# Gated expert mixture with residual, then indexed matrix step with residual

A Trainium2 kernel in raw Bass, and a series of changes to it. Each change is traced through the code, then its result is given.

The kernel adds eight routed experts and one shared expert to x, then adds a per-batch matrix chosen by `step` applied to the sum. TensorE forms gate, up and down products from operands split into a high and a low part, in units of one 128-column chunk of one four-batch tile. ScalarE applies Silu and rounds, VectorE multiplies, splits and scales by `coef`, and GpSimd splits weights and accumulates into `acc`. The eight PSUM banks are two `g_bank`, four `u_bank` and two `o_bank`, reused by unit or group number. During the last of the 144 units and after them the summed tiles are turned, multiplied by `T_plus`, copied to `res` and stored, and explicit semaphore counts order every hand-over between engines.

## The reference

~~~python
import numpy as np
import jax
import jax.numpy as jnp
def _softmax(x, axis=-1):
    return jax.nn.softmax(x, axis=axis)
def _gelu(x):
    return jax.nn.gelu(x, approximate=True)
def _silu(x):
    return jax.nn.silu(x)
def _sigmoid(x):
    return jax.nn.sigmoid(x)
def _layernorm(x, axis=-1, eps=1e-05):
    m = jnp.mean(x, axis=axis, keepdims=True)
    v = jnp.var(x, axis=axis, keepdims=True)
    return (x - m) / jnp.sqrt(v + eps)
def _scatter_add(tgt, idx, src, axis=0):
    return tgt.at[idx].add(src)
def _segment_sum(src, seg, n):
    return jax.ops.segment_sum(src, seg, n)
kernel_name = 'mk_cond_resid_d2_seqx_r8_de8ce0'
def setup_inputs(seed: int=0):
    np.random.seed(seed)
    _w = jnp.asarray
    def _rec_inputs():
        import jax
        import jax.numpy as jnp
        _rk = jax.random.key(seed)
        x = -0.0005207 + 1.001 * jax.random.normal(jax.random.fold_in(_rk, 1), (16, 128, 128), jnp.float32)
        _lenS = 128 - jax.random.randint(jax.random.fold_in(_rk, 7), (16,), 0, max(1, 128 // 4) + 1, jnp.int32)
        _lenS2 = 128 - jax.random.randint(jax.random.fold_in(_rk, 8), (16,), 0, max(1, 128 // 4) + 1, jnp.int32)
        fside_Bx8_0 = jax.random.uniform(jax.random.fold_in(_rk, 11), (16, 8), jnp.float32, 0.0, 0.556406)
        condB_sharedgateprob = jax.random.uniform(jax.random.fold_in(_rk, 12), (16,), jnp.float32, 0.0, 0.794948)
        itok_B_1_98 = jax.random.randint(jax.random.fold_in(_rk, 13), (16,), 1, 99, jnp.int32)
        return (x, fside_Bx8_0, condB_sharedgateprob, itok_B_1_98)
    x, fside_Bx8_0, condB_sharedgateprob, itok_B_1_98 = _rec_inputs()
    def _L0_cond_setup():
        import jax, jax.numpy as jnp
        import numpy as np
        E, B, S, D, F = (8, 2, 128, 128, 512)
        key = jax.random.key(seed)
        ks = jax.random.split(key, 9)
        sc_d = 1.0 / np.sqrt(D)
        sc_f = 1.0 / np.sqrt(F)
        hidden_states = jax.random.normal(ks[0], (B, S, D), dtype=jnp.float32)
        gating_probs = jax.nn.softmax(jax.random.normal(ks[1], (B, E), dtype=jnp.float32), axis=-1)
        shared_gate_prob = jax.nn.sigmoid(jax.random.normal(ks[2], (B, 1), dtype=jnp.float32))
        Wg = jax.random.normal(ks[3], (E, D, F), dtype=jnp.float32) * sc_d
        Wu = jax.random.normal(ks[4], (E, D, F), dtype=jnp.float32) * sc_d
        Wd = jax.random.normal(ks[5], (E, F, D), dtype=jnp.float32) * sc_f
        Sg = jax.random.normal(ks[6], (D, F), dtype=jnp.float32) * sc_d
        Su = jax.random.normal(ks[7], (D, F), dtype=jnp.float32) * sc_d
        Sd = jax.random.normal(ks[8], (F, D), dtype=jnp.float32) * sc_f
        return {'hidden_states': hidden_states, 'gating_probs': gating_probs, 'shared_gate_prob': shared_gate_prob, 'Wg': Wg, 'Wu': Wu, 'Wd': Wd, 'Sg': Sg, 'Su': Su, 'Sd': Sd}
    _L0_cond_all = _L0_cond_setup()
    _L0_cond_in = {k: v for k, v in _L0_cond_all.items() if k in ('Wg', 'Wu', 'Wd', 'Sg', 'Su', 'Sd')}
    del _L0_cond_all
    def _L1_cond_setup():
        import jax, jax.numpy as jnp
        import numpy as np
        B = 128
        D = 128
        K = 100
        key = jax.random.key(seed)
        kx, kt, ks = jax.random.split(key, 3)
        x = jax.random.normal(kx, (B, D, D), dtype=jnp.float32)
        T = jax.random.normal(kt, (K, D, D), dtype=jnp.float32)
        fwd_steps = jax.random.randint(ks, (B,), 1, K + 1, dtype=jnp.int64)
        return {'x': x, 'fwd_steps': fwd_steps, 'T': T}
    _L1_cond_all = _L1_cond_setup()
    _L1_cond_in = {k: v for k, v in _L1_cond_all.items() if k in ('T',)}
    del _L1_cond_all
    return {'x': x, 'fside_Bx8_0': fside_Bx8_0, 'condB_sharedgateprob': condB_sharedgateprob, 'itok_B_1_98': itok_B_1_98, 'L0_cond_Wg': _L0_cond_in['Wg'], 'L0_cond_Wu': _L0_cond_in['Wu'], 'L0_cond_Wd': _L0_cond_in['Wd'], 'L0_cond_Sg': _L0_cond_in['Sg'], 'L0_cond_Su': _L0_cond_in['Su'], 'L0_cond_Sd': _L0_cond_in['Sd'], 'L1_cond_T': _L1_cond_in['T']}
def reference(x, fside_Bx8_0, condB_sharedgateprob, itok_B_1_98, L0_cond_Wg, L0_cond_Wu, L0_cond_Wd, L0_cond_Sg, L0_cond_Su, L0_cond_Sd, L1_cond_T):
    import jax
    import jax.numpy as jnp
    def _L0_cond_ref(hidden_states, gating_probs, shared_gate_prob, Wg, Wu, Wd, Sg, Su, Sd):
        import jax, jax.numpy as jnp
        import numpy as np
        E, B, S, D, F = (8, 2, 128, 128, 512)
        h = hidden_states
        g = jnp.einsum('bsd,edf->ebsf', h, Wg)
        u = jnp.einsum('bsd,edf->ebsf', h, Wu)
        expert_outs = jnp.einsum('ebsf,efd->ebsd', jax.nn.silu(g) * u, Wd)
        expert_output = jnp.einsum('be,ebsd->bsd', gating_probs, expert_outs)
        shared = jnp.einsum('bsf,fd->bsd', jax.nn.silu(h @ Sg) * (h @ Su), Sd)
        sg = shared_gate_prob[:, :, None]
        return (1.0 - sg) * expert_output + sg * shared
    def _L1_cond_ref(x, fwd_steps, T):
        import jax, jax.numpy as jnp
        import numpy as np
        B = 128
        D = 128
        K = 100
        Tb = T[fwd_steps - 1]
        return jnp.einsum('bij,bjk->bik', Tb, x)
    x = x + _L0_cond_ref(x, fside_Bx8_0, condB_sharedgateprob[:, None], L0_cond_Wg, L0_cond_Wu, L0_cond_Wd, L0_cond_Sg, L0_cond_Su, L0_cond_Sd)
    x = x + _L1_cond_ref(x, itok_B_1_98, L1_cond_T)
    return x
_drawn_inputs = setup_inputs
def setup_inputs(seed=0):
    import zlib
    import numpy as np
    out = dict(_drawn_inputs(seed))
    spreads = {}
    factors = {}
    for name, (base, spread) in spreads.items():
        noise = np.random.default_rng([zlib.crc32(name.encode()), seed]).standard_normal(out[name].shape)
        drawn = base * np.exp(spread * noise) if base else spread * noise
        out[name] = jnp.asarray(drawn.astype(out[name].dtype))
    for name, factor in factors.items():
        out[name] = (out[name] * factor).astype(out[name].dtype)
    return out
~~~

## The kernel

This version passes the check below.

~~~python
from contextlib import ExitStack
import concourse.bass as bass
from concourse import mybir
P = 128
F32 = mybir.dt.float32
F32R = mybir.dt.float32r
ALU = mybir.AluOpType
ACT = mybir.ActivationFunctionType
def moe_then_step_kernel(
    nc: bass.Bass,
    xT: bass.AP,
    side: bass.AP,
    step: bass.AP,
    W_gu0: bass.AP,
    W_gu1: bass.AP,
    W_gu: bass.AP,
    W_d0: bass.AP,
    W_all: bass.AP,
    TT: bass.AP,
    z: bass.AP,
    out: bass.AP,
):
    S, B, D = out.shape
    E = W_all.shape[0]
    NC = W_all.shape[2]
    K = TT.shape[0]
    assert S == P and D == P
    BT = 4
    NT = B // BT
    W = BT * S
    U = NT * NC
    N_LOOP = (E - 2) * U
    LATE = N_LOOP + U
    N = LATE + 2 * U
    HR = 4
    LAG = 2
    PEEL_ACT = 6
    PEEL_DVE = 5
    EARLY = 3
    assert NC == 4 and NT == 4 and E % 2 == 0
    groups = [(E - 2, t) for t in range(NT)]
    groups += [(E - 1, t) for t in range(NT - 1)] + [(E, t) for t in range(NT - 1)]
    groups += [(E - 1, NT - 1), (E, NT - 1)]
    def place(k):
        return k // U % 2, k % U // NC, k % NC
    def late_place(n):
        e, t = groups[(n - N_LOOP) // NC]
        return e % 2, t, n % NC
    with ExitStack() as ctx:
        def sb(name, shape, dt=F32):
            return ctx.enter_context(nc.sbuf_tensor(name, shape, dt))
        def sem(name):
            return ctx.enter_context(nc.semaphore(name))
        zero = sb("zero", [P, P])
        x_hi = sb("x_hi", [P, NT, W], F32R)
        x_lo = sb("x_lo", [P, NT, W], F32R)
        w_raw = sb("w_raw", [P, 2, NC, 3, P])
        w_hi = sb("w_hi", [P, 2, NC, 3, P], F32R)
        w_lo = sb("w_lo", [P, 2, NC, 3, P], F32R)
        silu_g = sb("silu_g", [P, 2, W])
        h_hi = sb("h_hi", [P, HR, W], F32R)
        h_lo = sb("h_lo", [P, HR, W], F32R)
        scaled = sb("scaled", [P, 2, W])
        acc = sb("acc", [P, NT, W])
        yT = sb("yT", [P, NT, W])
        yB = sb("yB", [P, NT - 1, W])
        y = sb("y", [P, B, D])
        res = sb("res", [P, B, D])
        T_plus = sb("T_plus", [P, B, P])
        ident = sb("ident", [P, P])
        side_b = sb("side_b", [P, (E + 1) * B])
        rest_b = sb("rest_b", [P, B])
        coef = sb("coef", [P, (E + 1) * B])
        silu_0 = sb("silu_0", [P, 1])
        g_bank = [ctx.enter_context(nc.psum_tensor(f"g_bank{i}", [P, W], F32)) for i in range(2)]
        u_bank = [ctx.enter_context(nc.psum_tensor(f"u_bank{i}", [P, W], F32)) for i in range(HR)]
        o_bank = [ctx.enter_context(nc.psum_tensor(f"o_bank{i}", [P, W], F32)) for i in range(2)]
        x_in = [sem(f"x_in{i}") for i in range(3)]
        wc0_in = [sem(f"wc0_in{i}") for i in range(3)]
        wd0_in = sem("wd0_in")
        w_in = [sem(f"w_in{s}") for s in range(2)]
        c_in = sem("c_in")
        T_in = sem("T_in")
        yB_done = sem("yB_done")
        z_out = sem("z_out")
        y_in = [sem(f"y_in{t}") for t in range(NT - 1)]
        late_done = sem("late_done")
        zero_done = sem("zero_done")
        ident_done = sem("ident_done")
        coef_step = sem("coef_step")
        x_rounded = sem("x_rounded")
        w0_rounded = sem("w0_rounded")
        w_rounded = sem("w_rounded")
        w_ready = sem("w_ready")
        g_done = sem("g_done")
        g_read = sem("g_read")
        u_done = sem("u_done")
        h_done = sem("h_done")
        h_rounded = sem("h_rounded")
        split_done = sem("split_done")
        o_done = sem("o_done")
        scaled_done = sem("scaled_done")
        acc_done = sem("acc_done")
        T_done = sem("T_done")
        yT_done = sem("yT_done")
        y_turned = sem("y_turned")
        y_done = sem("y_done")
        r_done = sem("r_done")
        res_done = sem("res_done")
        stored = sem("stored")
        parts = [(t * BT, BT) for t in range(NT - 1)] + [((NT - 1) * BT + b, 1) for b in range(BT)]
        last_part = len(parts) - 1
        parts_of = [[i for i, (b, _) in enumerate(parts) if b // BT == t] for t in range(NT)]
        def part_bank(i):
            b, nb = parts[i]
            return [o_bank[0], g_bank[0], o_bank[0]][i] if nb == BT else u_bank[b % BT]
        MOVED = NT - 1
        SUM = [LATE + NC * (NT + t) + LAG for t in range(MOVED)]
        SUM_BANK = [o_bank[(len(groups) - 1 - d) % 2] for d in (4, 3, 2, 0)]
        SCALE_LAST = LATE + 2 * U - LAG
        STEP_0 = LATE + 24
        COPY_0 = LATE + 25
        Q = 32
        block = ctx.enter_context(nc.Block())
        @block.sync
        def _(sp):
            def load_expert(slot, e):
                sp.dma_start(w_raw[:, slot, :, :, :], W_all[e, :, :, :, :].rearrange("a p c m f -> (a p) c m f")).then_inc(w_in[slot], 16)
            def load_x(t0, t1, s):
                sp.dma_start(acc[:, t0:t1, :], xT[t0:t1, :, :].rearrange("t p w -> p t w")).then_inc(s, 16)
            load_x(0, 1, x_in[0])
            sp.dma_start(w_raw[:, 0, 0, 0:2, :], W_gu0[:, :, :]).then_inc(wc0_in[0], 16)
            sp.dma_start(w_raw[:, 0, 1, 0:2, :], W_gu1[:, :, :]).then_inc(wc0_in[1], 16)
            sp.dma_start(w_raw[:, 0, 2:NC, 0:2, :], W_gu[:, :, :, :]).then_inc(wc0_in[2], 16)
            sp.dma_start(w_raw[:, 0, :, 2, :], W_d0[:, :, :]).then_inc(wd0_in, 16)
            load_x(1, 2, x_in[1])
            sp.dma_start(side_b[:, :], side).then_inc(c_in, 16)
            load_x(2, NT, x_in[2])
            load_expert(1, slice(0, 1))
            sp.wait_ge(split_done, EARLY)
            with sp.Fori(1, E // 2) as pair:
                for slot in range(2):
                    sp.wait_ge(w_ready, 2 * NC * pair + NC * (slot - 1))
                    load_expert(slot, bass.ds(2 * pair + slot - 1, 1))
            with sp.Fori(0, B) as b:
                which = sp.value_load(step[bass.ds(b, 1)].rearrange("(a n) -> a n", a=1), min_val=1, max_val=K)
                sp.dma_start(T_plus[:, bass.ds(b, 1), :], TT[bass.ds(which - 1, 1), :, :].rearrange("n j i -> j n i")).then_inc(T_in, 16)
            sp.wait_ge(w_ready, NC * (E - 1))
            load_expert(0, slice(E - 1, E))
            for t in range(MOVED):
                sp.wait_ge(yB_done, t + 1)
                sp.dma_start(z[t, :, :, :].rearrange("b p f -> p b f"),
                             yB[:, t, :].rearrange("p (b f) -> p b f", b=BT)).then_inc(z_out, 16)
                sp.wait_ge(z_out, 16 * (t + 1))
                for q in range(P // Q):
                    sp.dma_start(y[q * Q:(q + 1) * Q, t * BT:(t + 1) * BT, :].rearrange("p b (i c) -> p (b i) c", c=Q),
                                 z[t, :, :, q * Q:(q + 1) * Q].rearrange("b (i p) c -> p (b i) c", p=Q)).then_inc(y_in[t], 16)
            def store(first, last):
                b0, b1 = parts[first][0], parts[last][0] + parts[last][1]
                sp.dma_start(out[:, b0:b1, :], res[:, b0:b1, :]).then_inc(stored, 16)
            sp.wait_ge(res_done, 1)
            store(0, 0)
            sp.wait_ge(late_done, 1)
            store(1, 1)
            for first, last in [(NT - 2, NT - 2), (NT - 1, NT), (NT + 1, NT + 2)]:
                sp.wait_ge(res_done, last)
                store(first, last)
            sp.wait_ge(stored, 16 * (NT + 1))
        @block.gpsimd
        def _(pool):
            nc.gpsimd.memset(ident[:, :], 0.0).then_inc(ident_done, 1)
            pool.wait_ge(ident_done, 1)
            nc.gpsimd.affine_select(out=ident[:, :], in_=ident[:, :], compare_op=ALU.not_equal, fill=1.0, base=0,
                                    pattern=[[-1, P]], channel_multiplier=1).then_inc(ident_done, 1)
            def low_part(slot, c, m):
                return nc.gpsimd.tensor_tensor(w_lo[:, slot, c, m, :], w_raw[:, slot, c, m, :],
                                               w_hi[:, slot, c, m, :].bitcast(F32), ALU.subtract)
            def split_chunk(slot, c, count):
                nc.gpsimd.tensor_copy(w_hi[:, slot, c, :, :], w_raw[:, slot, c, :, :]).then_inc(w_rounded, 1)
                pool.wait_ge(w_rounded, count + 1)
                low_part(slot, c, slice(0, 3)).then_inc(w_ready, 1)
            pool.wait_ge(w0_rounded, 2)
            low_part(0, 0, slice(0, 2)).then_inc(w_ready, 1)
            pool.wait_ge(split_done, EARLY)
            low_part(0, 2, slice(0, 2)).then_inc(w_ready, 1)
            pool.wait_ge(w0_rounded, 4)
            low_part(0, slice(0, NC), 2).then_inc(w_ready, 1)
            low_part(0, 3, slice(0, 2)).then_inc(w_ready, 1)
            def split_x(t):
                pool.wait_ge(x_rounded, t + 1)
                nc.gpsimd.tensor_tensor(x_lo[:, t, :], acc[:, t, :], x_hi[:, t, :].bitcast(F32),
                                        ALU.subtract).then_inc(acc_done, 1)
            split_x(1)
            pool.wait_ge(c_in, 16)
            share_b = side_b[:, E * B:(E + 1) * B]
            nc.gpsimd.tensor_scalar(rest_b[:, :], share_b, -1.0, 1.0, ALU.mult, ALU.add).then_inc(coef_step, 1)
            nc.gpsimd.tensor_copy(coef[:, E * B:(E + 1) * B], share_b).then_inc(coef_step, 1)
            pool.wait_ge(coef_step, 2)
            nc.gpsimd.tensor_tensor(coef[:, 0:E * B].rearrange("p (e b) -> p e b", b=B),
                                    side_b[:, 0:E * B].rearrange("p (e b) -> p e b", b=B),
                                    rest_b[:, :].unsqueeze(1).to_broadcast([P, E, B]), ALU.mult).then_inc(coef_step, 1)
            for t in range(2, NT):
                split_x(t)
            def add_group(group, t):
                pool.wait_ge(acc_done, group + NT - 1)
                pool.wait_ge(scaled_done, group + 1)
                nc.gpsimd.tensor_tensor(acc[:, t, :], acc[:, t, :], scaled[:, t % 2, :], ALU.add).then_inc(acc_done, 1)
            def add_and_split(e, par, t):
                slot = (par + 1) % 2
                if t == 0:
                    pool.wait_ge(w_in[slot], 8 * e + 16)
                add_group(NT * (e + par) + t, t)
                if t < 2:
                    for c in (2 * t, 2 * t + 1):
                        split_chunk(slot, c, NC * (e + par) + c)
            with pool.Fori(0, E - 2, 2) as e:
                for par in range(2):
                    for t in range(NT):
                        add_and_split(e, par, t)
            for t in range(NT):
                add_and_split(E - 2, 0, t)
            for t in range(NT - 1):
                add_and_split(E - 2, 1, t)
            def add_unit(t):
                tile = slice(t * BT, (t + 1) * BT)
                nc.gpsimd.tensor_tensor(T_plus[:, tile, :], T_plus[:, tile, :],
                                        ident[:, :].unsqueeze(1).to_broadcast([P, BT, P]), ALU.add).then_inc(T_done, 1)
            pool.wait_ge(T_in, 16 * B)
            for t in range(NT):
                add_unit(t)
            add_group(E * NT - 1, NT - 1)
        @block.scalar
        def _(act):
            def silu(n, k):
                act.wait_ge(g_done, n + 1)
                nc.scalar.activation(silu_g[:, k % 2, :], g_bank[k % 2][:, :], ACT.Silu).then_inc(g_read, 1)
            def round_h(n, k):
                act.wait_ge(h_done, n + 1)
                nc.scalar.activation(h_hi[:, k % HR, :], u_bank[k % HR][:, :], ACT.Copy).then_inc(h_rounded, 1)
            def copy_y(i):
                b, nb = parts[i]
                act.wait_ge(y_turned, i - NT + 2)
                nc.scalar.activation(y[:, b:b + nb, :], part_bank(i)[:, 0:nb * D].rearrange("p (b d) -> p b d", b=nb),
                                     ACT.Copy).then_inc(y_done, 1)
            def round_x(t):
                act.wait_ge(x_in[min(t, 2)], 16)
                nc.scalar.activation(x_hi[:, t, :], acc[:, t, :], ACT.Copy).then_inc(x_rounded, 1)
            def round_w0(c, m):
                nc.scalar.activation(w_hi[:, 0, c, m, :], w_raw[:, 0, c, m, :], ACT.Copy).then_inc(w0_rounded, 1)
            act.wait_ge(zero_done, 1)
            nc.scalar.activation(silu_0[:, :], zero[:, 0:1], ACT.Silu)
            act.wait_ge(wc0_in[0], 16)
            for m in range(2):
                round_w0(0, m)
            act.wait_ge(wc0_in[1], 16)
            round_w0(1, slice(0, 2))
            silu(0, 0)
            act.wait_ge(wd0_in, 16)
            round_w0(slice(0, NC), 2)
            silu(1, 1)
            round_h(0, 0)
            round_x(1)
            for n in range(2, PEEL_ACT):
                silu(n, n)
                round_h(n - 1, n - 1)
                if n >= PEEL_ACT - 2:
                    round_x(NT - PEEL_ACT + n)
            with act.Fori(0, N - U, U) as n0:
                for k in range(PEEL_ACT, U + PEEL_ACT):
                    silu(n0 + k, k)
                    round_h(n0 + k - 1, k - 1)
            for n in range(N - U + PEEL_ACT, N + 1):
                if n < N:
                    silu(n, n)
                round_h(n - 1, n - 1)
            late = slice(BT, 2 * BT)
            act.wait_ge(r_done, 2)
            nc.scalar.activation(res[:, late, :], part_bank(1)[:, :].rearrange("p (b d) -> p b d", b=BT), ACT.Copy).then_inc(late_done, 1)
            for i in range(NT - 1, len(parts)):
                copy_y(i)
        @block.vector
        def _(dve):
            def make_h(n, k):
                dve.wait_ge(g_read, n + 1)
                dve.wait_ge(u_done, n + 1)
                nc.vector.tensor_tensor(u_bank[k % HR][:, :], u_bank[k % HR][:, :], silu_g[:, k % 2, :],
                                        ALU.mult).then_inc(h_done, 1)
            def split_h(n, k):
                dve.wait_ge(h_rounded, n + 1)
                nc.vector.tensor_tensor(h_lo[:, k % HR, :], u_bank[k % HR][:, :], h_hi[:, k % HR, :].bitcast(F32),
                                        ALU.subtract).then_inc(split_done, 1)
            def scale_group(m, t, done, bank):
                dve.wait_ge(o_done, done)
                dve.wait_ge(acc_done, m + NT - 2)
                nc.vector.tensor_tensor(scaled[:, t % 2, :].rearrange("p (b s) -> p b s", b=BT),
                                        bank[:, :].rearrange("p (b s) -> p b s", b=BT),
                                        coef[:, bass.ds(m * BT, BT)].unsqueeze(2).to_broadcast([P, BT, S]),
                                        ALU.mult).then_inc(scaled_done, 1)
            def add_shared(b):
                t, j = divmod(b, BT)
                s = slice(j * S, (j + 1) * S)
                nc.vector.scalar_tensor_tensor(out=yT[:, t, s], in0=SUM_BANK[t][:, s], scalar=coef[:, E * B + b:E * B + b + 1],
                                               in1=acc[:, t, s], op0=ALU.mult, op1=ALU.add).then_inc(yT_done, 1)
            def copy_result(i):
                b, nb = parts[i]
                dve.wait_ge(r_done, i + 1)
                nc.vector.tensor_copy(res[:, b:b + nb, :], part_bank(i)[:, 0:nb * D].rearrange("p (b d) -> p b d", b=nb))\
                    .then_inc(res_done, 1)
            nc.vector.memset(zero[:, :], 0.0).then_inc(zero_done, 1)
            dve.wait_ge(x_in[0], 16)
            nc.vector.tensor_copy(x_hi[:, 0, :], acc[:, 0, :]).then_inc(x_rounded, 1)
            dve.wait_ge(x_rounded, 1)
            nc.vector.tensor_tensor(x_lo[:, 0, :], acc[:, 0, :], x_hi[:, 0, :].bitcast(F32), ALU.subtract).then_inc(split_done, 1)
            dve.wait_ge(w0_rounded, 3)
            nc.vector.tensor_tensor(w_lo[:, 0, 1, 0:2, :], w_raw[:, 0, 1, 0:2, :], w_hi[:, 0, 1, 0:2, :].bitcast(F32),
                                    ALU.subtract).then_inc(split_done, 1)
            dve.wait_ge(wc0_in[2], 16)
            nc.vector.tensor_copy(w_hi[:, 0, 2:NC, 0:2, :], w_raw[:, 0, 2:NC, 0:2, :]).then_inc(split_done, 1)
            make_h(0, 0)
            make_h(1, 1)
            split_h(0, 0)
            for n in range(2, PEEL_DVE):
                make_h(n, n)
                split_h(n - 1, n - 1)
            with dve.Fori(0, (E - 1) * NT, NT) as m0:
                for k in range(PEEL_DVE, U + PEEL_DVE):
                    if k == NC + LAG:
                        dve.wait_ge(coef_step, 3)
                    if k in range(NC + LAG, U + PEEL_DVE, NC):
                        t = (k - NC - LAG) // NC
                        scale_group(m0 + t, t, m0 + t + 1, o_bank[t % 2])
                    make_h(m0 * NC + k, k)
                    split_h(m0 * NC + k - 1, k - 1)
            for n in range(LATE + PEEL_DVE, N + 1):
                if n in range(LATE + NC + LAG, SUM[0], NC):
                    t = (n - LATE - NC - LAG) // NC
                    scale_group((E - 1) * NT + t, t, (E - 1) * NT + t + 1, o_bank[t % 2])
                if n == SCALE_LAST:
                    scale_group(E * NT - 1, NT - 1, (E + 1) * NT - 1, o_bank[0])
                if n in SUM:
                    t = SUM.index(n)
                    dve.wait_ge(o_done, E * NT + t)
                    dve.wait_ge(acc_done, E * NT + t)
                    for j in range(BT):
                        add_shared(t * BT + j)
                if n - 1 in SUM:
                    t = SUM.index(n - 1)
                    dve.wait_ge(yT_done, BT * (t + 1))
                    nc.vector.transpose(yB[:, t, :], yT[:, t, :]).then_inc(yB_done, 1)
                if n == COPY_0:
                    copy_result(0)
                if n < N:
                    make_h(n, n)
                split_h(n - 1, n - 1)
            dve.wait_ge(o_done, (E + 1) * NT)
            dve.wait_ge(acc_done, NT - 1 + E * NT)
            for j in range(BT):
                add_shared((NT - 1) * BT + j)
            for i in range(NT - 2, len(parts)):
                copy_result(i)
        @block.tensor
        def _(pe):
            def product(bank, w, x_h, x_l, start, stop):
                nc.tensor.matmul(bank, w_hi[:, w[0], w[1], w[2], :], x_h, start=start, stop=False)
                nc.tensor.matmul(bank, w_hi[:, w[0], w[1], w[2], :], x_l, start=False, stop=False)
                return nc.tensor.matmul(bank, w_lo[:, w[0], w[1], w[2], :], x_h, start=False, stop=stop)
            def project_g(n, k, at):
                slot, t, c = at
                pe.wait_ge(g_read, n - 1)
                product(g_bank[k % 2][:, :], (slot, c, 0), x_hi[:, t, :], x_lo[:, t, :],
                        True, True).then_inc(g_done, 1)
            def project_u(n, k, at):
                slot, t, c = at
                if k >= LAG:
                    pe.wait_ge(split_done, EARLY + n + 1 - HR)
                product(u_bank[k % HR][:, :], (slot, c, 1), x_hi[:, t, :], x_lo[:, t, :],
                        True, True).then_inc(u_done, 1)
            def project_down(n, k, at):
                w = (at[0], at[2], 2)
                c, slot = k % NC, k % HR
                bank = o_bank[k // NC % 2]
                pe.wait_ge(h_rounded, n + 1)
                nc.tensor.matmul(bank[:, :], w_hi[:, w[0], w[1], w[2], :], h_hi[:, slot, :], start=c == 0, stop=False)
                nc.tensor.matmul(bank[:, :], w_lo[:, w[0], w[1], w[2], :], h_hi[:, slot, :], start=False, stop=False)
                pe.wait_ge(split_done, EARLY + n + 1)
                last = nc.tensor.matmul(bank[:, :], w_hi[:, w[0], w[1], w[2], :], h_lo[:, slot, :],
                                        start=False, stop=c == NC - 1)
                if c == NC - 1:
                    last.then_inc(o_done, 1)
            def turn_y(i):
                b, nb = parts[i]
                pe.wait_ge(yT_done, b + nb)
                for j in range(nb):
                    t, s = (b + j) // BT, ((b + j) % BT) * S
                    last = nc.tensor.transpose(part_bank(i)[:, j * D:(j + 1) * D], yT[:, t, s:s + S], ident[:, :])
                last.then_inc(y_turned, 1)
            def step_b(i, j):
                b, nb = parts[i]
                last = nc.tensor.matmul(part_bank(i)[:, j * D:(j + 1) * D], T_plus[:, b + j, :], y[:, b + j, :],
                                        start=True, stop=True)
                if j == nb - 1:
                    last.then_inc(r_done, 1)
            def wait_step(i):
                pe.wait_ge(T_done, parts[i][0] // BT + 1)
                if i < MOVED:
                    pe.wait_ge(y_in[i], 64)
                else:
                    pe.wait_ge(y_done, i - NT + 2)
            def step_y(i):
                wait_step(i)
                for j in range(parts[i][1]):
                    step_b(i, j)
            def warm_up(n):
                for _ in range(n):
                    nc.tensor.matmul(o_bank[1][:, 0:P], nought, nought, start=True, stop=True)
            nought = nc.const_aps.tensor(0.0, (P, P), F32)
            warm_up(8)
            def opening(x_part, w_part, start, stop):
                for bank, m in ((g_bank[0], 0), (u_bank[0], 1)):
                    last = nc.tensor.matmul(bank[:, :], w_part[:, 0, 0, m, :], x_part[:, 0, :], start=start, stop=stop)
                    if stop:
                        last.then_inc(u_done if m else g_done, 1)
            pe.wait_ge(x_rounded, 1)
            for bank, m in ((g_bank[0], 0), (u_bank[0], 1)):
                pe.wait_ge(w0_rounded, m + 1)
                nc.tensor.matmul(bank[:, :], w_hi[:, 0, 0, m, :], x_hi[:, 0, :], start=True, stop=False)
            pe.wait_ge(split_done, 1)
            opening(x_lo, w_hi, False, False)
            pe.wait_ge(w_ready, 1)
            opening(x_hi, w_lo, False, True)
            pe.wait_ge(w0_rounded, 3)
            nc.tensor.matmul(g_bank[1][:, :], w_hi[:, 0, 1, 0, :], x_hi[:, 0, :], start=True, stop=False)
            nc.tensor.matmul(g_bank[1][:, :], w_hi[:, 0, 1, 0, :], x_lo[:, 0, :], start=False, stop=False)
            pe.wait_ge(split_done, 2)
            nc.tensor.matmul(g_bank[1][:, :], w_lo[:, 0, 1, 0, :], x_hi[:, 0, :], start=False, stop=True).then_inc(g_done, 1)
            project_u(1, 1, place(1))
            with pe.Fori(0, E - 2, 2) as e:
                for k in range(LAG, 2 * U + LAG):
                    if k == LAG:
                        pe.wait_ge(w_ready, 2)
                    if k == LAG + 1:
                        pe.wait_ge(w_ready, NC)
                    if k % U == 0:
                        pe.wait_ge(w_ready, NC * (e + k // U + 1))
                    if k in range(NC, U, NC):
                        pe.wait_ge(acc_done, k // NC)
                    project_g(e * U + k, k, place(k))
                    project_u(e * U + k, k, place(k))
                    if k == LAG:
                        pe.wait_ge(w_ready, 3)
                    project_down(e * U + k - LAG, k - LAG, place(k - LAG))
            for n in range(N_LOOP + LAG, N):
                if n == LATE:
                    pe.wait_ge(w_ready, NC * E)
                if n in range(LATE + NC * (NT - 1), LATE + NC * NT):
                    pe.wait_ge(w_ready, NC * E + n % NC + 1)
                if n == STEP_0:
                    pe.wait_ge(yT_done, 2 * BT)
                    step_y(0)
                project_g(n, n, late_place(n))
                project_u(n, n, late_place(n))
                if n == STEP_0 + LAG:
                    pe.wait_ge(res_done, 1)
                if n == N - 1:
                    pe.wait_ge(yT_done, MOVED * BT)
                for d in {N - 2: [], N - 1: [N - 4, N - 3]}.get(n, [n - LAG]):
                    project_down(d, d, late_place(d))
            pe.wait_ge(g_read, N - 1)
            step_y(1)
            project_down(N - 2, N - 2, late_place(N - 2))
            project_down(N - 1, N - 1, late_place(N - 1))
            pe.wait_ge(scaled_done, E * NT)
            wait_step(MOVED - 1)
            step_b(MOVED - 1, 0)
            step_b(MOVED - 1, 1)
            turn_y(NT - 1)
            step_b(MOVED - 1, 2)
            turn_y(NT)
            step_b(MOVED - 1, 3)
            turn_y(NT + 1)
            turn_y(NT + 2)
            for j in range(BT):
                step_y(NT - 1 + j)
def kernel(**inputs):
    import numpy as _np
    import concourse.bacc as _bacc
    from concourse import mybir as _mybir
    from concourse.bass_utils import run_bass_kernel_spmd as _run
    P_, NC_ = 128, 4
    x = _np.asarray(inputs["x"])
    B_, S_, D_ = x.shape
    def pack(gate, up, down):
        e = gate.shape[0]
        g = gate.reshape(e, P_, NC_, P_)
        u = up.reshape(e, P_, NC_, P_)
        d = down.reshape(e, NC_, P_, P_).transpose(0, 2, 1, 3)
        return _np.stack([g, u, d], axis=3)
    routed = pack(*[_np.asarray(inputs[f"L0_cond_W{k}"]) for k in "gud"])
    shared = pack(*[_np.asarray(inputs[f"L0_cond_S{k}"])[None] for k in "gud"])
    side = _np.concatenate([_np.asarray(inputs["fside_Bx8_0"]).T.reshape(-1), _np.asarray(inputs["condB_sharedgateprob"])])
    laid = {
        "xT": x.transpose(2, 0, 1).reshape(D_, 4, -1).transpose(1, 0, 2),
        "side": _np.tile(side[None, :], (P_, 1)),
        "step": _np.asarray(inputs["itok_B_1_98"]),
        "W_gu0": routed[0, :, 0, 0:2],
        "W_gu1": routed[0, :, 1, 0:2],
        "W_gu": routed[0, :, 2:, 0:2],
        "W_d0": routed[0, :, :, 2],
        "W_all": _np.concatenate([routed[1:], shared], axis=0),
        "TT": _np.asarray(inputs["L1_cond_T"]).transpose(0, 2, 1),
    }
    nc = _bacc.Bacc("TRN2", target_bir_lowering=False, num_devices=1)
    arrays, args = {}, []
    for name in laid:
        a = _np.ascontiguousarray(laid[name])
        arrays[f"in_{name}"] = a
        args.append(nc.dram_tensor(f"in_{name}", a.shape, _mybir.dt.from_np(a.dtype), kind="ExternalInput").ap())
    args.append(nc.dram_tensor("turned_y", (3, 4, P_, P_), _mybir.dt.float32, kind="Internal").ap())
    args.append(nc.dram_tensor("out_y", (S_, B_, D_), _mybir.dt.float32, kind="ExternalOutput").ap())
    moe_then_step_kernel(nc, *args)
    r = _run(nc, [arrays], core_ids=[0])
    return _np.ascontiguousarray(_np.asarray(r.results[0]["out_y"]).transpose(1, 0, 2))
~~~

## The check

Each version is built for the chip and then run in the instruction-level simulator with its race detector on. The run must end, and the outputs must be finite and agree with the reference within bounds. A version can fail by a data race (a PSUM bank conflict among them), a semaphore race, a deadlock, NaN or inf, wrong values, a read of memory that it has not written, or a refusal by the build. The simulator fills memory that was never written with NaN and refuses most reads of bytes that still belong to an earlier tile.

## Change 1, to the kernel above

~~~diff
--- before.py
+++ after.py
@@ -85,6 +85,8 @@
         z_out = sem("z_out")
         y_in = [sem(f"y_in{t}") for t in range(NT - 1)]
         late_done = sem("late_done")
+        last_scaled = sem("last_scaled")
+        last_sum = sem("last_sum")
         zero_done = sem("zero_done")
         ident_done = sem("ident_done")
         coef_step = sem("coef_step")
@@ -111,10 +113,14 @@
         parts = [(t * BT, BT) for t in range(NT - 1)] + [((NT - 1) * BT + b, 1) for b in range(BT)]
         last_part = len(parts) - 1
         parts_of = [[i for i, (b, _) in enumerate(parts) if b // BT == t] for t in range(NT)]
+        def stepped(i):
+            return 1 + (i if i < NT - 1 else NT - 1 + IN_TURN.index(i))
         def part_bank(i):
             b, nb = parts[i]
             return [o_bank[0], g_bank[0], o_bank[0]][i] if nb == BT else u_bank[b % BT]
         MOVED = NT - 1
+        IN_TURN = [NT - 1, NT, NT + 2, NT + 1]
+        last_cols = slice((BT - 1) * S, BT * S)
         SUM = [LATE + NC * (NT + t) + LAG for t in range(MOVED)]
         SUM_BANK = [o_bank[(len(groups) - 1 - d) % 2] for d in (4, 3, 2, 0)]
         SCALE_LAST = LATE + 2 * U - LAG
@@ -162,9 +168,11 @@
             store(0, 0)
             sp.wait_ge(late_done, 1)
             store(1, 1)
-            for first, last in [(NT - 2, NT - 2), (NT - 1, NT), (NT + 1, NT + 2)]:
-                sp.wait_ge(res_done, last)
-                store(first, last)
+            sp.wait_ge(res_done, 2)
+            store(NT - 2, NT - 2)
+            sp.wait_ge(res_done, 3)
+            sp.wait_ge(late_done, 2)
+            store(NT - 1, NT)
             sp.wait_ge(stored, 16 * (NT + 1))
         @block.gpsimd
         def _(pool):
@@ -229,6 +237,9 @@
             for t in range(NT):
                 add_unit(t)
             add_group(E * NT - 1, NT - 1)
+            pool.wait_ge(acc_done, NT - 1 + E * NT)
+            pool.wait_ge(last_scaled, 1)
+            nc.gpsimd.tensor_tensor(yT[:, NT - 1, last_cols], acc[:, NT - 1, last_cols], scaled[:, 0, 0:S], ALU.add).then_inc(last_sum, 1)
         @block.scalar
         def _(act):
             def silu(n, k):
@@ -239,7 +250,7 @@
                 nc.scalar.activation(h_hi[:, k % HR, :], u_bank[k % HR][:, :], ACT.Copy).then_inc(h_rounded, 1)
             def copy_y(i):
                 b, nb = parts[i]
-                act.wait_ge(y_turned, i - NT + 2)
+                act.wait_ge(y_turned, IN_TURN.index(i) + 1)
                 nc.scalar.activation(y[:, b:b + nb, :], part_bank(i)[:, 0:nb * D].rearrange("p (b d) -> p b d", b=nb),
                                      ACT.Copy).then_inc(y_done, 1)
             def round_x(t):
@@ -273,11 +284,23 @@
                 if n < N:
                     silu(n, n)
                 round_h(n - 1, n - 1)
-            late = slice(BT, 2 * BT)
-            act.wait_ge(r_done, 2)
-            nc.scalar.activation(res[:, late, :], part_bank(1)[:, :].rearrange("p (b d) -> p b d", b=BT), ACT.Copy).then_inc(late_done, 1)
-            for i in range(NT - 1, len(parts)):
+            def copy_late(i):
+                b, nb = parts[i]
+                act.wait_ge(r_done, stepped(i))
+                nc.scalar.activation(res[:, b:b + nb, :], part_bank(i)[:, 0:nb * D].rearrange("p (b d) -> p b d", b=nb),
+                                     ACT.Copy).then_inc(late_done, 1)
+            copy_late(1)
+            act.wait_ge(o_done, (E + 1) * NT)
+            act.wait_ge(acc_done, NT - 1 + E * NT)
+            nc.scalar.activation(scaled[:, 0, 0:S], SUM_BANK[NT - 1][:, last_cols], ACT.Copy,
+                                 scale=coef[:, (E + 1) * B - 1:(E + 1) * B]).then_inc(last_scaled, 1)
+            for i in IN_TURN:
                 copy_y(i)
+            copy_late(NT)
+            copy_late(NT + 1)
+            act.wait_ge(late_done, 3)
+            act.wait_ge(res_done, 4)
+            act.dma_start(out[:, B - 2:B, :], res[:, B - 2:B, :]).then_inc(stored, 16)
         @block.vector
         def _(dve):
             def make_h(n, k):
@@ -303,7 +326,7 @@
                                                in1=acc[:, t, s], op0=ALU.mult, op1=ALU.add).then_inc(yT_done, 1)
             def copy_result(i):
                 b, nb = parts[i]
-                dve.wait_ge(r_done, i + 1)
+                dve.wait_ge(r_done, stepped(i))
                 nc.vector.tensor_copy(res[:, b:b + nb, :], part_bank(i)[:, 0:nb * D].rearrange("p (b d) -> p b d", b=nb))\
                     .then_inc(res_done, 1)
             nc.vector.memset(zero[:, :], 0.0).then_inc(zero_done, 1)
@@ -354,9 +377,9 @@
                 split_h(n - 1, n - 1)
             dve.wait_ge(o_done, (E + 1) * NT)
             dve.wait_ge(acc_done, NT - 1 + E * NT)
-            for j in range(BT):
+            for j in range(BT - 1):
                 add_shared((NT - 1) * BT + j)
-            for i in range(NT - 2, len(parts)):
+            for i in (NT - 2, NT - 1, NT + 2):
                 copy_result(i)
         @block.tensor
         def _(pe):
@@ -389,7 +412,10 @@
                     last.then_inc(o_done, 1)
             def turn_y(i):
                 b, nb = parts[i]
-                pe.wait_ge(yT_done, b + nb)
+                if i == last_part:
+                    pe.wait_ge(last_sum, 1)
+                else:
+                    pe.wait_ge(yT_done, b + nb)
                 for j in range(nb):
                     t, s = (b + j) // BT, ((b + j) % BT) * S
                     last = nc.tensor.transpose(part_bank(i)[:, j * D:(j + 1) * D], yT[:, t, s:s + S], ident[:, :])
@@ -405,7 +431,7 @@
                 if i < MOVED:
                     pe.wait_ge(y_in[i], 64)
                 else:
-                    pe.wait_ge(y_done, i - NT + 2)
+                    pe.wait_ge(y_done, IN_TURN.index(i) + 1)
             def step_y(i):
                 wait_step(i)
                 for j in range(parts[i][1]):
@@ -471,16 +497,15 @@
             project_down(N - 1, N - 1, late_place(N - 1))
             pe.wait_ge(scaled_done, E * NT)
             wait_step(MOVED - 1)
-            step_b(MOVED - 1, 0)
-            step_b(MOVED - 1, 1)
+            for j in range(3):
+                step_b(MOVED - 1, j)
             turn_y(NT - 1)
-            step_b(MOVED - 1, 2)
             turn_y(NT)
             step_b(MOVED - 1, 3)
+            turn_y(NT + 2)
             turn_y(NT + 1)
-            turn_y(NT + 2)
-            for j in range(BT):
-                step_y(NT - 1 + j)
+            for i in IN_TURN:
+                step_y(i)
 def kernel(**inputs):
     import numpy as _np
     import concourse.bacc as _bacc
~~~

The last batch's shared sum moves from VectorE's `add_shared` to a ScalarE scale and a GpSimd add, and the closing turns, steps and copies are reordered through `IN_TURN`, with the stores regrouped. Two things are to be checked: whether `scaled[:, 0, 0:S]` and `SUM_BANK[NT - 1]` are safe to access when ScalarE uses them, and whether each count on `y_turned`, `y_done`, `r_done`, `res_done` and `late_done` names the intended part.

`SUM_BANK[NT - 1]` comes from d = 0 with 12 groups, so it is `o_bank[11 % 2]`, `o_bank[1]`. The last earlier reader of `scaled[:, 0, :]` is GpSimd's add for group 30, which raises `acc_done` to 34; ScalarE waits for 35, so that slot is free.

ScalarE reads columns 384 to 511 of `o_bank[1]` after `o_done` 36 and `acc_done` 35. VectorE's three `add_shared` calls read columns 0 to 383 of that bank after the same two counts. VectorE's last wait on ScalarE before them is `h_rounded` 144, and only GpSimd awaits `last_scaled`, so neither read is ordered against the other. The Trainium skill (PSUM — Partial Sum Buffer) says two engines in one bank and quadrant at once collide, reads and disjoint columns included. All 128 partitions are touched by both.

`IN_TURN` is 3, 4, 6, 5, matching the turns, copies and steps; `stepped` gives 4, 5, 7, 6 for parts 3 to 6. Those counts name the right parts, but none separates the two reads of `o_bank[1]`, which race.

Verdict: it fails with a data race.

Result: the version failed with a data race.

~~~text
PsumBankConflict: PSUM bank conflict (core 0): DVE READ(o_bank1) and the earlier Activation READ(o_bank1) both use PSUM bank 7, partitions 0-31, and nothing orders them: the earlier instruction is Activation instruction #298 and engine DVE is only synchronized with Activation instructions through #296. Two engines may not access one 2048-byte PSUM bank within the same 32-partition quadrant at the same time, reads included and whether or not their bytes overlap (here partitions 0-127 on Activation and 0-127 on DVE): the bank is one single-ported RAM per partition and the hardware does not arbitrate. On trn2 the NEFF runs to completion and NRT reports TRAINIUM_NC_ERROR_TYPE_PSUM_COLLISION (NRT_EXEC_COMPLETED_WITH_ERR, code 1004), a colliding read can return corrupted data and a colliding Activation or DVE write is mostly dropped; measured for every pairing of a PE write, an Activation read or write and a DVE read or write in one block, clean across quadrants and across banks. Order the two with a semaphore wait, or put them on different banks. (neuron-cc's scheduler fences such pairs, in a pass concourse does not run; Tile serializes the accesses to each PSUM bank.)
[cut]
~~~

## Change 2, to the kernel above

~~~diff
--- before.py
+++ after.py
@@ -389,7 +389,7 @@
                     last.then_inc(o_done, 1)
             def turn_y(i):
                 b, nb = parts[i]
-                pe.wait_ge(yT_done, b + nb)
+                pe.wait_ge(yT_done, MOVED * BT + (b - MOVED * BT) // 2 + 1)
                 for j in range(nb):
                     t, s = (b + j) // BT, ((b + j) % BT) * S
                     last = nc.tensor.transpose(part_bank(i)[:, j * D:(j + 1) * D], yT[:, t, s:s + S], ident[:, :])
~~~

In `turn_y`, the count of `yT_done` that TensorE waits for now rises once for every two batches of the last tile. Two things are to be checked: whether the awaited count of `yT_done` implies that `add_shared` has written the slice of `yT` that each transpose reads, and whether every call of `turn_y` passes a part for which the new expression is meant.

`add_shared` runs once per batch and each call adds 1 to `yT_done`. The three moved tiles bring it to 12; then batches 12, 13, 14 and 15 bring it to 13, 14, 15 and 16, each after writing its own 128 columns of `yT[:, 3, :]`. The new expression `MOVED * BT + (b - MOVED * BT) // 2 + 1` gives 13, 13, 14 and 14 for those batches. For batch 12 the count 13 is exact. `turn_y(NT)` handles batch 13 and waits for 13, a count reached before the write of columns 128 to 255 has completed. No other TensorE wait before that transpose covers VectorE's second call, so the read of `yT` races with its write.

The calls are `turn_y(NT - 1)` to `turn_y(NT + 2)`, parts 3 to 6, with b from 12 to 15. All lie in the last tile, so the expression's offset of 12 suits every call. Batches 14 and 15 have the same fault, waiting for 14 where their writes finish at 15 and 16, but `turn_y(NT)` stands before them in TensorE's program and meets it first.

Verdict: it fails with a data race.

Result: the version failed with a data race.

~~~text
RaceCondition: Single-core race (core 0)
READ(yT) without proper synchronization with prior op WRITE(yT) which is DVE instruction #343, but this READ is only synchronized with DVE instructions through #342.
Prior Instruction I-905 : DVE TensorScalarPtr out=[dt.float32@yT_set+1664:[[2048, 128], [1, 128]]] in=[dt.float32@o_bank1_set+128:[[512, 128], [1, 128]], dt.float32@coef_set+141:[[144, 128], [1, 1]], dt.float32@acc_set+1664:[[2048, 128], [1, 128]]] op0=AluOpType.mult reverse0=False op1=AluOpType.add reverse1=False apply_transpose=False is_tensor_scalar_addr=False is_scalar_tensor_tensor=True is_tensor_tensor_scan=False negate_second_output=False  update:S[yT_done]++1
[cut]
~~~

## Change 3, to the kernel above

~~~diff
--- before.py
+++ after.py
@@ -52,8 +52,8 @@
         def sem(name):
             return ctx.enter_context(nc.semaphore(name))
         zero = sb("zero", [P, P])
-        x_hi = sb("x_hi", [P, NT, W], F32R)
-        x_lo = sb("x_lo", [P, NT, W], F32R)
+        x_hi = sb("x_hi", [P, NT + 1, W], F32R)
+        x_lo = sb("x_lo", [P, NT + 1, W], F32R)
         w_raw = sb("w_raw", [P, 2, NC, 3, P])
         w_hi = sb("w_hi", [P, 2, NC, 3, P], F32R)
         w_lo = sb("w_lo", [P, 2, NC, 3, P], F32R)
@@ -88,6 +88,7 @@
         zero_done = sem("zero_done")
         ident_done = sem("ident_done")
         coef_step = sem("coef_step")
+        xs_step = sem("xs_step")
         x_rounded = sem("x_rounded")
         w0_rounded = sem("w0_rounded")
         w_rounded = sem("w_rounded")
@@ -162,9 +163,11 @@
             store(0, 0)
             sp.wait_ge(late_done, 1)
             store(1, 1)
-            for first, last in [(NT - 2, NT - 2), (NT - 1, NT), (NT + 1, NT + 2)]:
-                sp.wait_ge(res_done, last)
-                store(first, last)
+            sp.wait_ge(res_done, 2)
+            store(NT - 2, NT - 2)
+            sp.wait_ge(res_done, 3)
+            sp.wait_ge(late_done, 2)
+            store(NT - 1, NT)
             sp.wait_ge(stored, 16 * (NT + 1))
         @block.gpsimd
         def _(pool):
@@ -201,6 +204,13 @@
                                     rest_b[:, :].unsqueeze(1).to_broadcast([P, E, B]), ALU.mult).then_inc(coef_step, 1)
             for t in range(2, NT):
                 split_x(t)
+            share = coef[:, E * B + B - BT:E * B + B].unsqueeze(2).to_broadcast([P, BT, S])
+            nc.gpsimd.tensor_tensor(yT[:, NT - 1, :].rearrange("p (b s) -> p b s", b=BT),
+                                    acc[:, NT - 1, :].rearrange("p (b s) -> p b s", b=BT), share, ALU.mult).then_inc(xs_step, 1)
+            pool.wait_ge(xs_step, 1)
+            nc.gpsimd.tensor_copy(x_hi[:, NT, :], yT[:, NT - 1, :]).then_inc(xs_step, 1)
+            pool.wait_ge(xs_step, 2)
+            nc.gpsimd.tensor_tensor(x_lo[:, NT, :], yT[:, NT - 1, :], x_hi[:, NT, :].bitcast(F32), ALU.subtract).then_inc(xs_step, 1)
             def add_group(group, t):
                 pool.wait_ge(acc_done, group + NT - 1)
                 pool.wait_ge(scaled_done, group + 1)
@@ -273,11 +283,19 @@
                 if n < N:
                     silu(n, n)
                 round_h(n - 1, n - 1)
-            late = slice(BT, 2 * BT)
-            act.wait_ge(r_done, 2)
-            nc.scalar.activation(res[:, late, :], part_bank(1)[:, :].rearrange("p (b d) -> p b d", b=BT), ACT.Copy).then_inc(late_done, 1)
+            def copy_late(i):
+                b, nb = parts[i]
+                act.wait_ge(r_done, i + 1)
+                nc.scalar.activation(res[:, b:b + nb, :], part_bank(i)[:, 0:nb * D].rearrange("p (b d) -> p b d", b=nb),
+                                     ACT.Copy).then_inc(late_done, 1)
+            copy_late(1)
             for i in range(NT - 1, len(parts)):
                 copy_y(i)
+            copy_late(NT)
+            copy_late(NT + 2)
+            act.wait_ge(late_done, 3)
+            act.wait_ge(res_done, 4)
+            act.dma_start(out[:, B - 2:B, :], res[:, B - 2:B, :]).then_inc(stored, 16)
         @block.vector
         def _(dve):
             def make_h(n, k):
@@ -354,9 +372,10 @@
                 split_h(n - 1, n - 1)
             dve.wait_ge(o_done, (E + 1) * NT)
             dve.wait_ge(acc_done, NT - 1 + E * NT)
-            for j in range(BT):
-                add_shared((NT - 1) * BT + j)
-            for i in range(NT - 2, len(parts)):
+            for half in range(2):
+                s = slice(half * 2 * S, (half + 1) * 2 * S)
+                nc.vector.tensor_tensor(yT[:, NT - 1, s], o_bank[1][:, s], acc[:, NT - 1, s], ALU.add).then_inc(yT_done, 1)
+            for i in (NT - 2, NT - 1, NT + 1):
                 copy_result(i)
         @block.tensor
         def _(pe):
@@ -369,11 +388,12 @@
                 pe.wait_ge(g_read, n - 1)
                 product(g_bank[k % 2][:, :], (slot, c, 0), x_hi[:, t, :], x_lo[:, t, :],
                         True, True).then_inc(g_done, 1)
-            def project_u(n, k, at):
+            def project_u(n, k, at, scaled_x=False):
                 slot, t, c = at
+                xt = NT if scaled_x else t
                 if k >= LAG:
                     pe.wait_ge(split_done, EARLY + n + 1 - HR)
-                product(u_bank[k % HR][:, :], (slot, c, 1), x_hi[:, t, :], x_lo[:, t, :],
+                product(u_bank[k % HR][:, :], (slot, c, 1), x_hi[:, xt, :], x_lo[:, xt, :],
                         True, True).then_inc(u_done, 1)
             def project_down(n, k, at):
                 w = (at[0], at[2], 2)
@@ -389,7 +409,7 @@
                     last.then_inc(o_done, 1)
             def turn_y(i):
                 b, nb = parts[i]
-                pe.wait_ge(yT_done, b + nb)
+                pe.wait_ge(yT_done, MOVED * BT + (b - MOVED * BT) // 2 + 1)
                 for j in range(nb):
                     t, s = (b + j) // BT, ((b + j) % BT) * S
                     last = nc.tensor.transpose(part_bank(i)[:, j * D:(j + 1) * D], yT[:, t, s:s + S], ident[:, :])
@@ -458,7 +478,9 @@
                     pe.wait_ge(yT_done, 2 * BT)
                     step_y(0)
                 project_g(n, n, late_place(n))
-                project_u(n, n, late_place(n))
+                if n == N - NC:
+                    pe.wait_ge(xs_step, 3)
+                project_u(n, n, late_place(n), n >= N - NC)
                 if n == STEP_0 + LAG:
                     pe.wait_ge(res_done, 1)
                 if n == N - 1:
@@ -471,10 +493,9 @@
             project_down(N - 1, N - 1, late_place(N - 1))
             pe.wait_ge(scaled_done, E * NT)
             wait_step(MOVED - 1)
-            step_b(MOVED - 1, 0)
-            step_b(MOVED - 1, 1)
+            for j in range(3):
+                step_b(MOVED - 1, j)
             turn_y(NT - 1)
-            step_b(MOVED - 1, 2)
             turn_y(NT)
             step_b(MOVED - 1, 3)
             turn_y(NT + 1)
~~~

The last shared group takes its up-projection from a pre-scaled copy of x, so two half-tile adds replace four `add_shared` calls, and the closing steps, copies and stores are rearranged. Two things are to be checked: whether slot `NT` of `x_hi` and `x_lo` holds x times the share before `project_u` reads it, and whether the waits on `yT_done`, `res_done` and `late_done` match the new increments.

GpSimd multiplies `acc[:, 3, :]`, still plain x, by `coef` columns 140 to 143 into `yT[:, 3, :]`; its earlier `pool.wait_ge(coef_step, 2)` covers those columns. The rounding into slot 4 of `x_hi` waits for `xs_step` 1, the subtraction into `x_lo` waits for 2, and completes at 3. TensorE waits for 3 at n = 140, and only units 140 to 143, group (8, 3), pass `scaled_x` true. The gate keeps slot 3, so the share enters each h once and `o_bank[1]` holds the scaled shared term. VectorE overwrites `yT[:, 3, :]` after `o_done` 36, which follows TensorE's `xs_step` wait.

The two half-tile adds take `yT_done` from 12 to 13 and 14. `turn_y` asks 13, 13, 14, 14 for batches 12 to 15, and each half holds two batches. `res_done` counts parts 0, 2, 3, 5 as 1 to 4; `late_done` counts parts 1, 4, 6 as 1 to 3. SyncE stores parts 3 and 4 after 3 and 2, ScalarE stores parts 5 and 6 after 4 and 3, and five stores make `stored` 80.

Verdict: it passes the check.

Result: the version passed the check.

## Change 4, on top of change 3

~~~diff
--- before.py
+++ after.py
@@ -478,9 +478,7 @@
                     pe.wait_ge(yT_done, 2 * BT)
                     step_y(0)
                 project_g(n, n, late_place(n))
-                if n == N - NC:
-                    pe.wait_ge(xs_step, 3)
-                project_u(n, n, late_place(n), n >= N - NC)
+                project_u(n, n, late_place(n))
                 if n == STEP_0 + LAG:
                     pe.wait_ge(res_done, 1)
                 if n == N - 1:
@@ -493,9 +491,10 @@
             project_down(N - 1, N - 1, late_place(N - 1))
             pe.wait_ge(scaled_done, E * NT)
             wait_step(MOVED - 1)
-            for j in range(3):
-                step_b(MOVED - 1, j)
+            step_b(MOVED - 1, 0)
+            step_b(MOVED - 1, 1)
             turn_y(NT - 1)
+            step_b(MOVED - 1, 2)
             turn_y(NT)
             step_b(MOVED - 1, 3)
             turn_y(NT + 1)
~~~

The last group's `project_u` calls return to the unscaled x without the `xs_step` wait, and the third `step_b` of part `MOVED - 1` moves back behind `turn_y(NT - 1)`. Two things are to be checked: whether the shared term that VectorE adds into `yT[:, NT - 1, s]` has been multiplied by its share from `coef`, and whether the reordered TensorE steps can each meet their waits.

In the version it starts from, VectorE forms `yT[:, NT - 1, s]` with `o_bank[1][:, s]`, `acc[:, NT - 1, s]` and `ALU.add`; that line holds no `coef`. The share came in only through slot `NT` of `x_hi` and `x_lo`, read when `scaled_x` is true. Now every `project_u` call leaves `scaled_x` false, so units 140 to 143 read slot 3, plain x. `o_bank[1]` then holds the bare shared output, and for batches 12 to 15 `yT` gets x + routed + shared where the reference has share times shared. The shares are drawn between 0 and 0.794948, so at least 0.205 of the shared output is added in excess, and the step matrix multiplies that error again.

`step_b(MOVED - 1, 2)` now follows `turn_y(NT - 1)`, which waits for `yT_done` 13. VectorE reaches 13 after `o_done` 36 and `acc_done` 35, both produced without that step, and it asks for `r_done` 3 only after both half-tile adds. The order can be met. The run ends with finite, wrong values in a quarter of the batches.

Verdict: it gives wrong values.

Result: the version gave wrong values.

~~~text
output 0 (16, 128, 128): relative error 1.962e-01 (under 2e-2 is asked for); farthest at (15, 13, 58): -24.212657928466797 for -0.05552315711975098
~~~

## Change 5, to the kernel above

~~~diff
--- before.py
+++ after.py
@@ -116,7 +116,7 @@
             return [o_bank[0], g_bank[0], o_bank[0]][i] if nb == BT else u_bank[b % BT]
         MOVED = NT - 1
         SUM = [LATE + NC * (NT + t) + LAG for t in range(MOVED)]
-        SUM_BANK = [o_bank[(len(groups) - 1 - d) % 2] for d in (4, 3, 2, 0)]
+        SUM_BANK = [o_bank[(len(groups) - 1 - d) % 2] for d in (4, 3, 2)]
         SCALE_LAST = LATE + 2 * U - LAG
         STEP_0 = LATE + 24
         COPY_0 = LATE + 25
~~~

The tuple from which `SUM_BANK` is built loses its last entry, so the list holds three banks, not four. Two things are to be checked: whether every call of `add_shared`, those for tile `NT - 1` included, finds an entry of `SUM_BANK` at its index, and whether the remaining entries still name the bank that holds each tile's shared product.

`add_shared` computes `t, j = divmod(b, BT)` and takes `SUM_BANK[t][:, s]` as its PSUM operand. Under `if n in SUM:` t is 0, 1 or 2, for batches 0 to 11. After the unit loop VectorE's block runs `for j in range(BT):` with `add_shared((NT - 1) * BT + j)`, whose first call passes b = 12, and `divmod(12, 4)` gives t = 3. The list built from (4, 3, 2) has length 3, so its highest index is 2. The lookup `SUM_BANK[3]` happens while Python builds VectorE's block, when the operand is formed, so an index error stops the build before any instruction can be simulated.

The three kept entries are (11 - 4) % 2 = 1, (11 - 3) % 2 = 0 and (11 - 2) % 2 = 1. The shared groups of tiles 0, 1 and 2 stand at positions 7, 8 and 9 of `groups`, and `o_bank[k // NC % 2]` puts them in banks 1, 0 and 1. Those entries are right; the missing fourth one alone ends the build, at the first closing `add_shared`.

Verdict: the build refuses it.

Result: the version was refused by the build.

~~~text
IndexError: list index out of range
  line 520, in kernel: moe_then_step_kernel(nc, *args)
  line 281, in moe_then_step_kernel: @block.vector
  line 358, in _: add_shared((NT - 1) * BT + j)
  line 302, in add_shared: nc.vector.scalar_tensor_tensor(out=yT[:, t, s], in0=SUM_BANK[t][:, s], scalar=coef[:, E * B + b:E * B + b + 1],
~~~
